# Rebalancing of the dt capping between engines, timing of the expert-weight split, expert register loads, and an Activation reorder

A Trainium2 kernel in raw Bass, reviewed for correctness before it was run.

## The reference

~~~python
import numpy as np
import jax
import jax.numpy as jnp
def _softmax(x, axis=-1):
    return jax.nn.softmax(x, axis=axis)
def _gelu(x):
    return jax.nn.gelu(x, approximate=True)
def _silu(x):
    return jax.nn.silu(x)
def _sigmoid(x):
    return jax.nn.sigmoid(x)
def _layernorm(x, axis=-1, eps=1e-05):
    m = jnp.mean(x, axis=axis, keepdims=True)
    v = jnp.var(x, axis=axis, keepdims=True)
    return (x - m) / jnp.sqrt(v + eps)
def _scatter_add(tgt, idx, src, axis=0):
    return tgt.at[idx].add(src)
def _segment_sum(src, seg, n):
    return jax.ops.segment_sum(src, seg, n)
kernel_name = 'mk_early_fusion_embed_d1_tok_img1024_r4_af8871'
def setup_inputs(seed: int=0):
    np.random.seed(seed)
    _w = jnp.asarray
    def _rec_inputs():
        import jax
        import jax.numpy as jnp
        _rk = jax.random.key(seed)
        x = -0.00016672 + 0.999947 * jax.random.normal(jax.random.fold_in(_rk, 1), (32, 96, 96, 3), jnp.float32)
        x_txt = jax.random.randint(jax.random.fold_in(_rk, 51), (32, 32), 0, 250, jnp.int32)
        return (x, x_txt)
    x, x_txt = _rec_inputs()
    def _L0_tok_setup():
        import jax, jax.numpy as jnp
        import numpy as np
        P = 16
        E = 256
        def patchify(images, patch_size):
            B, H, W, C = images.shape
            hp, wp = (H // patch_size, W // patch_size)
            x = images.reshape(B, hp, patch_size, wp, patch_size, C)
            x = x.transpose(0, 1, 3, 2, 4, 5)
            return x.reshape(B, hp * wp, patch_size * patch_size * C)
        key = jax.random.key(seed)
        k_img, k_w, k_b, k_pos = jax.random.split(key, 4)
        B, H, W, C = (64, 96, 96, 3)
        patch_dim = P * P * C
        patch_count = H // P * (W // P)
        images = jax.random.normal(k_img, (B, H, W, C), dtype=jnp.float32)
        W_proj = jax.random.normal(k_w, (E, patch_dim), dtype=jnp.float32) * patch_dim ** (-0.5)
        b_proj = jax.random.normal(k_b, (E,), dtype=jnp.float32) * 0.02
        pos_emb = jax.random.normal(k_pos, (patch_count, E), dtype=jnp.float32) * 0.02
        return {'images': images, 'W_proj': W_proj, 'b_proj': b_proj, 'pos_emb': pos_emb}
    _L0_tok_all = _L0_tok_setup()
    _L0_tok_in = {k: v for k, v in _L0_tok_all.items() if k in ('W_proj', 'b_proj', 'pos_emb')}
    del _L0_tok_all
    def _L0_txt_setup():
        import math
        import jax, jax.numpy as jnp
        import numpy as np
        PAD_IDX = 1
        SEP_ID = 4
        STARTPOS = 1025
        BSZ, SEQ_LEN, EMBED_DIM = (32, 1024, 256)
        def _build_table(num_cons, dim, padding_idx, startpos):
            half = dim // 2
            freqs = jnp.exp(jnp.arange(half, dtype=jnp.float32) * -(math.log(10000.0) / (half - 1)))
            ang = jnp.arange(startpos, startpos + num_cons, dtype=jnp.float32)[:, None] * freqs[None, :]
            tab = jnp.concatenate([jnp.sin(ang), jnp.cos(ang)], axis=1)
            return tab.at[padding_idx].set(0.0)
        def _positions(tokens):
            L = tokens.shape[1]
            valid = jnp.cumprod((tokens != PAD_IDX).astype(jnp.int32), axis=1).astype(bool)
            j = jnp.arange(L, dtype=jnp.int32)
            sep_j = jnp.where(tokens == SEP_ID, j, 0)
            last_sep = jax.lax.associative_scan(jnp.maximum, sep_j, axis=1)
            pos = j - last_sep + 2
            return jnp.where(valid, pos, 1)
        key = jax.random.key(seed)
        tokens = jax.random.randint(key, (BSZ, SEQ_LEN), 0, 250, dtype=jnp.int64)
        num_cons = PAD_IDX + 1 + SEQ_LEN
        weights = _build_table(num_cons, EMBED_DIM, PAD_IDX, STARTPOS)
        return {'input': tokens, 'weights': weights}
    _L0_txt_all = _L0_txt_setup()
    _L0_txt_in = {k: v for k, v in _L0_txt_all.items() if k in ('weights',)}
    del _L0_txt_all
    def _L0_attn_setup():
        import jax, jax.numpy as jnp
        import numpy as np
        D_MODEL = 256
        HIDDEN = 512
        D_STATE = 16
        KERN = 3
        BATCH = 2
        SEQ = 512
        def _layernorm(x, g, b, eps=1e-05):
            m = jnp.mean(x, axis=-1, keepdims=True)
            v = jnp.var(x, axis=-1, keepdims=True)
            return (x - m) * jax.lax.rsqrt(v + eps) * g + b
        key = jax.random.key(seed)
        ks = jax.random.split(key, 10)
        w_scale = 0.02
        return {'x': jax.random.normal(ks[0], (BATCH, SEQ, D_MODEL), jnp.float32), 'W_x': jax.random.normal(ks[1], (HIDDEN, D_MODEL), jnp.float32) * w_scale, 'b_x': jnp.zeros((HIDDEN,), jnp.float32), 'W_g': jax.random.normal(ks[2], (HIDDEN, D_MODEL), jnp.float32) * w_scale, 'b_g': jnp.zeros((HIDDEN,), jnp.float32), 'conv_w': jax.random.normal(ks[3], (HIDDEN, 1, KERN), jnp.float32) * 0.3, 'conv_b': jnp.zeros((HIDDEN,), jnp.float32), 'A_raw': jax.random.normal(ks[4], (HIDDEN, D_STATE), jnp.float32), 'B_ssm': jax.random.normal(ks[5], (HIDDEN, D_STATE), jnp.float32), 'C_ssm': jax.random.normal(ks[6], (HIDDEN, D_STATE), jnp.float32), 'W_dt': jax.random.normal(ks[7], (HIDDEN, D_MODEL), jnp.float32) * w_scale, 'b_dt': jnp.zeros((HIDDEN,), jnp.float32), 'W_out': jax.random.normal(ks[8], (D_MODEL, HIDDEN), jnp.float32) * w_scale, 'b_out': jnp.zeros((D_MODEL,), jnp.float32), 'ln_g': jnp.ones((D_MODEL,), jnp.float32), 'ln_b': jnp.zeros((D_MODEL,), jnp.float32)}
    _L0_attn_all = _L0_attn_setup()
    _L0_attn_in = {k: v for k, v in _L0_attn_all.items() if k in ('W_x', 'b_x', 'W_g', 'b_g', 'conv_w', 'conv_b', 'A_raw', 'B_ssm', 'C_ssm', 'W_dt', 'b_dt', 'W_out', 'b_out', 'ln_g', 'ln_b')}
    del _L0_attn_all
    def _L0_ffn_setup():
        import jax, jax.numpy as jnp
        import numpy as np
        EPS_LN = 1e-05
        EPS_GATE = 1e-08
        def layer_norm(x, gamma, beta):
            mu = jnp.mean(x, axis=-1, keepdims=True)
            var = jnp.mean(jnp.square(x - mu), axis=-1, keepdims=True)
            return (x - mu) * jax.lax.rsqrt(var + EPS_LN) * gamma + beta
        key = jax.random.key(seed)
        ks = jax.random.split(key, 8)
        B, S, D, E, H = (4, 1024, 256, 4, 512)
        s_in = 1.0 / np.sqrt(D)
        s_h = 1.0 / np.sqrt(H)
        return {'h': jax.random.normal(ks[0], (B, S, D), dtype=jnp.float32), 'router_w': jax.random.uniform(ks[1], (E, D), jnp.float32, -s_in, s_in), 'rn_g': jnp.ones((D,), jnp.float32), 'rn_b': jnp.zeros((D,), jnp.float32), 'w1': jax.random.uniform(ks[2], (E, D, H), jnp.float32, -s_in, s_in), 'ln_g': jnp.ones((E, H), jnp.float32), 'ln_b': jnp.zeros((E, H), jnp.float32), 'w2': jax.random.uniform(ks[3], (E, H, D), jnp.float32, -s_h, s_h), 'on_g': jnp.ones((D,), jnp.float32), 'on_b': jnp.zeros((D,), jnp.float32)}
    _L0_ffn_all = _L0_ffn_setup()
    _L0_ffn_in = {k: v for k, v in _L0_ffn_all.items() if k in ('router_w', 'rn_g', 'rn_b', 'w1', 'ln_g', 'ln_b', 'w2', 'on_g', 'on_b')}
    del _L0_ffn_all
    return {'x': x, 'x_txt': x_txt, 'L0_tok_W_proj': _L0_tok_in['W_proj'], 'L0_tok_b_proj': _L0_tok_in['b_proj'], 'L0_tok_pos_emb': _L0_tok_in['pos_emb'], 'L0_txt_weights': _L0_txt_in['weights'], 'L0_attn_W_x': _L0_attn_in['W_x'], 'L0_attn_b_x': _L0_attn_in['b_x'], 'L0_attn_W_g': _L0_attn_in['W_g'], 'L0_attn_b_g': _L0_attn_in['b_g'], 'L0_attn_conv_w': _L0_attn_in['conv_w'], 'L0_attn_conv_b': _L0_attn_in['conv_b'], 'L0_attn_A_raw': _L0_attn_in['A_raw'], 'L0_attn_B_ssm': _L0_attn_in['B_ssm'], 'L0_attn_C_ssm': _L0_attn_in['C_ssm'], 'L0_attn_W_dt': _L0_attn_in['W_dt'], 'L0_attn_b_dt': _L0_attn_in['b_dt'], 'L0_attn_W_out': _L0_attn_in['W_out'], 'L0_attn_b_out': _L0_attn_in['b_out'], 'L0_attn_ln_g': _L0_attn_in['ln_g'], 'L0_attn_ln_b': _L0_attn_in['ln_b'], 'L0_ffn_router_w': _L0_ffn_in['router_w'], 'L0_ffn_rn_g': _L0_ffn_in['rn_g'], 'L0_ffn_rn_b': _L0_ffn_in['rn_b'], 'L0_ffn_w1': _L0_ffn_in['w1'], 'L0_ffn_ln_g': _L0_ffn_in['ln_g'], 'L0_ffn_ln_b': _L0_ffn_in['ln_b'], 'L0_ffn_w2': _L0_ffn_in['w2'], 'L0_ffn_on_g': _L0_ffn_in['on_g'], 'L0_ffn_on_b': _L0_ffn_in['on_b']}
def reference(x, x_txt, L0_tok_W_proj, L0_tok_b_proj, L0_tok_pos_emb, L0_txt_weights, L0_attn_W_x, L0_attn_b_x, L0_attn_W_g, L0_attn_b_g, L0_attn_conv_w, L0_attn_conv_b, L0_attn_A_raw, L0_attn_B_ssm, L0_attn_C_ssm, L0_attn_W_dt, L0_attn_b_dt, L0_attn_W_out, L0_attn_b_out, L0_attn_ln_g, L0_attn_ln_b, L0_ffn_router_w, L0_ffn_rn_g, L0_ffn_rn_b, L0_ffn_w1, L0_ffn_ln_g, L0_ffn_ln_b, L0_ffn_w2, L0_ffn_on_g, L0_ffn_on_b):
    import jax
    import jax.numpy as jnp
    def _L0_tok_ref(images, W_proj, b_proj, pos_emb):
        import jax, jax.numpy as jnp
        import numpy as np
        P = 16
        E = 256
        def patchify(images, patch_size):
            B, H, W, C = images.shape
            hp, wp = (H // patch_size, W // patch_size)
            x = images.reshape(B, hp, patch_size, wp, patch_size, C)
            x = x.transpose(0, 1, 3, 2, 4, 5)
            return x.reshape(B, hp * wp, patch_size * patch_size * C)
        patches = patchify(images, P)
        out = jnp.einsum('bnd,ed->bne', patches, W_proj) + b_proj + pos_emb[None, :, :]
        return out
    def _L0_txt_ref(input, weights):
        import math
        import jax, jax.numpy as jnp
        import numpy as np
        PAD_IDX = 1
        SEP_ID = 4
        STARTPOS = 1025
        BSZ, SEQ_LEN, EMBED_DIM = (32, 1024, 256)
        def _build_table(num_cons, dim, padding_idx, startpos):
            half = dim // 2
            freqs = jnp.exp(jnp.arange(half, dtype=jnp.float32) * -(math.log(10000.0) / (half - 1)))
            ang = jnp.arange(startpos, startpos + num_cons, dtype=jnp.float32)[:, None] * freqs[None, :]
            tab = jnp.concatenate([jnp.sin(ang), jnp.cos(ang)], axis=1)
            return tab.at[padding_idx].set(0.0)
        def _positions(tokens):
            L = tokens.shape[1]
            valid = jnp.cumprod((tokens != PAD_IDX).astype(jnp.int32), axis=1).astype(bool)
            j = jnp.arange(L, dtype=jnp.int32)
            sep_j = jnp.where(tokens == SEP_ID, j, 0)
            last_sep = jax.lax.associative_scan(jnp.maximum, sep_j, axis=1)
            pos = j - last_sep + 2
            return jnp.where(valid, pos, 1)
        pos = _positions(input)
        return jnp.take(weights, pos, axis=0)
    def _L0_attn_ref(x, W_x, b_x, W_g, b_g, conv_w, conv_b, A_raw, B_ssm, C_ssm, W_dt, b_dt, W_out, b_out, ln_g, ln_b):
        import jax, jax.numpy as jnp
        import numpy as np
        D_MODEL = 256
        HIDDEN = 512
        D_STATE = 16
        KERN = 3
        BATCH = 2
        SEQ = 512
        def _layernorm(x, g, b, eps=1e-05):
            m = jnp.mean(x, axis=-1, keepdims=True)
            v = jnp.var(x, axis=-1, keepdims=True)
            return (x - m) * jax.lax.rsqrt(v + eps) * g + b
        u = jnp.einsum('bld,hd->blh', x, W_x) + b_x
        g = jax.nn.sigmoid(jnp.einsum('bld,hd->blh', x, W_g) + b_g)
        pad = conv_w.shape[-1] // 2
        h = jax.lax.conv_general_dilated(jnp.transpose(u, (0, 2, 1)), conv_w, window_strides=(1,), padding=[(pad, pad)], feature_group_count=conv_w.shape[0], dimension_numbers=('NCH', 'OIH', 'NCH')) + conv_b[None, :, None]
        h = jnp.transpose(h, (0, 2, 1))
        u = u * g + h * (1.0 - g)
        dt = jax.nn.softplus(jnp.einsum('bld,hd->blh', x, W_dt) + b_dt).mean(axis=(0, 1))
        dt = jnp.clip(dt, 0.001, 2.0)
        A = -jax.nn.softplus(A_raw)
        A_d = jnp.exp(A * dt[:, None])
        B_d = (A_d - 1.0) / (A + 1e-06) * B_ssm
        Bsz, L, H = u.shape
        S = A_d.shape[1]
        def step(carry, u_t):
            new = A_d[None] * carry + B_d[None] * u_t[:, :, None]
            y_t = jnp.einsum('bhs,hs->bh', new, C_ssm)
            return (new, y_t)
        init = jnp.zeros((Bsz, H, S), dtype=u.dtype)
        _, ys = jax.lax.scan(step, init, jnp.transpose(u, (1, 0, 2)))
        y = jnp.transpose(ys, (1, 0, 2))
        out = jnp.einsum('blh,dh->bld', y, W_out) + b_out
        return _layernorm(x + out, ln_g, ln_b)
    def _L0_ffn_ref(h, router_w, rn_g, rn_b, w1, ln_g, ln_b, w2, on_g, on_b):
        import jax, jax.numpy as jnp
        import numpy as np
        EPS_LN = 1e-05
        EPS_GATE = 1e-08
        def layer_norm(x, gamma, beta):
            mu = jnp.mean(x, axis=-1, keepdims=True)
            var = jnp.mean(jnp.square(x - mu), axis=-1, keepdims=True)
            return (x - mu) * jax.lax.rsqrt(var + EPS_LN) * gamma + beta
        D = h.shape[-1]
        h_norm = layer_norm(h, rn_g, rn_b)
        g = jax.nn.softmax(jnp.einsum('bsd,ed->bse', h_norm, router_w), axis=-1)
        top2_w, top2_idx = jax.lax.top_k(g, 2)
        top2_w = top2_w / (jnp.sum(top2_w, axis=-1, keepdims=True) + EPS_GATE)
        hid = jnp.einsum('bsd,edh->bseh', h, w1)
        hid = jax.nn.relu(layer_norm(hid, ln_g, ln_b))
        expert_out = jnp.einsum('bseh,ehd->bsed', hid, w2)
        idx = jnp.broadcast_to(top2_idx[..., None], top2_idx.shape + (D,))
        top2_out = jnp.take_along_axis(expert_out, idx, axis=-2)
        out = jnp.sum(top2_out * top2_w[..., None], axis=-2)
        return layer_norm(out, on_g, on_b)
    h = _L0_tok_ref(x, L0_tok_W_proj, L0_tok_b_proj, L0_tok_pos_emb)
    h = jnp.concatenate([h, _L0_txt_ref(x_txt, L0_txt_weights)], axis=1)
    h = h + _L0_attn_ref(_layernorm(h, axis=-1), L0_attn_W_x, L0_attn_b_x, L0_attn_W_g, L0_attn_b_g, L0_attn_conv_w, L0_attn_conv_b, L0_attn_A_raw, L0_attn_B_ssm, L0_attn_C_ssm, L0_attn_W_dt, L0_attn_b_dt, L0_attn_W_out, L0_attn_b_out, L0_attn_ln_g, L0_attn_ln_b)
    h = h + _L0_ffn_ref(_layernorm(h, axis=-1), L0_ffn_router_w, L0_ffn_rn_g, L0_ffn_rn_b, L0_ffn_w1, L0_ffn_ln_g, L0_ffn_ln_b, L0_ffn_w2, L0_ffn_on_g, L0_ffn_on_b)
    return h
_drawn_inputs = setup_inputs
def setup_inputs(seed=0):
    import zlib
    import numpy as np
    out = dict(_drawn_inputs(seed))
    spreads = {'L0_attn_b_x': (0.0, 0.1),
     'L0_attn_b_g': (0.0, 0.1),
     'L0_attn_conv_b': (0.0, 0.1),
     'L0_attn_b_dt': (0.0, 0.1),
     'L0_attn_b_out': (0.0, 0.1),
     'L0_attn_ln_g': (1.0, 0.2),
     'L0_attn_ln_b': (0.0, 0.1),
     'L0_ffn_rn_g': (1.0, 0.2),
     'L0_ffn_rn_b': (0.0, 0.1),
     'L0_ffn_ln_g': (1.0, 0.2),
     'L0_ffn_ln_b': (0.0, 0.1),
     'L0_ffn_on_g': (1.0, 0.2),
     'L0_ffn_on_b': (0.0, 0.1)}
    factors = {}
    for name, (base, spread) in spreads.items():
        noise = np.random.default_rng([zlib.crc32(name.encode()), seed]).standard_normal(out[name].shape)
        drawn = base * np.exp(spread * noise) if base else spread * noise
        out[name] = jnp.asarray(drawn.astype(out[name].dtype))
    for name, factor in factors.items():
        out[name] = (out[name] * factor).astype(out[name].dtype)
    return out
~~~

## The kernel before

This version passed the check below.

Parts that the change does not touch are left out, as marked.

~~~python
from contextlib import ExitStack
import concourse.bass as bass
from concourse import mybir
F32 = mybir.dt.float32
F32R = mybir.dt.float32r
I32 = mybir.dt.int32
U32 = mybir.dt.uint32
ALU = mybir.AluOpType
ACT = mybir.ActivationFunctionType
AX = mybir.AxisListType.X
P = 128
def build_kernel(nc, ins, out):
    B, IMG, _, CH = ins["x"].shape
    LT = ins["x_txt"].shape[1]
    D, PD = ins["L0_tok_W_proj"].shape
    PS = 16
    HP = IMG // PS
    LI = HP * HP
    L = LI + LT
    H, S = ins["L0_attn_A_raw"].shape
    E, _, HF = ins["L0_ffn_w1"].shape
    N = L * B
    NT = N // P
    TPT = P // B
    EARLY, LATEST = range(0, 2), range(15, NT)
    PARTS = [range(2, 9), range(9, 15)]
    NTI = LI // TPT
    DC, HC = D // P, H // P
    EPS = 1e-5
    BLOCKS = [(n, min(512, N - n)) for n in range(0, N, 512)]
    NB = len(BLOCKS)
    GB = B // 2
    ROWS = GB * HP
    CK = PD // P
    KT = CK // 2
    PWC = PS * CH
    NH0 = NT - NTI
    QN, QH = 16, H // HC // 16
    QC = QH * HC
    NBLK = [(2 * P * len(t) + E * (P - 1)) // P for t in PARTS]
    FIRST = [0, NBLK[0]]
    STRIDE = [len(t) + 1 for t in PARTS]
    NONE = [E * n for n in STRIDE]
    NK = sum(NBLK)
    TAB = (max(NBLK) + 3) // 4 * 4
    DEEP = 8
    FILL = 11
    FILLS = sum((n + FILL) // FILL for n in NONE)
    DX = D + 2
    LR = (L + 15) // 16 * 16
    stack = ExitStack()
    with stack:
        def sb(name, shape, dt=F32):
            return stack.enter_context(nc.sbuf_tensor(name, shape, dt))
        sems = {}
        def sem(name):
            if name not in sems:
                sems[name] = stack.enter_context(nc.semaphore(name))
# ... lines 59 to 144 left out
        TOP = nc.sbuf_usable_end
# ... lines 146 to 149 left out
        WT = place(R2, R3, *[(f"WT{w}_{v}", [P, DC, H], F32R) for w in ("dt", "x", "g") for v in ("hi", "lo")])
        WT = [WT[0:2], WT[2:4], WT[4:6]]
        AUX = R1 + size(NT, D) + size(NT, DX)
# ... lines 153 to 159 left out
        RAW = AUX + size(HC, D) + size(2, D) + size(D)
        assert AUX + size(HC, D) + size(2, D) + size(D) <= R2 + 2 * size(DC, H) and RAW + size(E, DC, HF) <= R3
        w1raw = at("w1raw", [P, E, DC, HF], RAW)
        XI, pT_lo1, pT_hi, WpT_hi, WpT_lo, Wpr, Wr0, Wr1, Wr2 = place(
# ... lines 164 to 188 left out
        TOEP = [0, 1, 2, 3, 0, 1, 2, 3, 0, 1, 2, 4, 5, 6, 7, 0]
        toep_use = lambda q: TOEP[:q].count(TOEP[q]) + 1
        hr, ysd, wd = place(R5, R6, ("hr", [P, 3, HC, P]), ("ysd", [P, len(EARLY), E, D]),
                            ("wd", [P, len(EARLY) + len(LATEST), E]))
# ... lines 193 to 207 left out
        h0d = nc.dram_tensor("h0_spill", [NT, P, D], F32).ap()
        xsd = [nc.dram_tensor(f"sorted_x{p}", [(NONE[p] + 1) * P, DX], F32).ap() for p in range(2)]
        yd = nc.dram_tensor("expert_y", [2 * N + NK * P, D], F32).ap()
        kpd = nc.dram_tensor("ssm_kernels", [QN, LR + L - 1, QC], F32).ap()
        bank = [stack.enter_context(nc.psum_tensor(f"bank{i}", [P, 512], F32)) for i in range(8)]
# ... lines 213 to 220 left out
        def vecs(name):
            first = 0
            for n in VECS:
                count = rows(n).shape[0]
                if n == name:
                    return first, count
                first += count
        VECS = ["L0_attn_b_x", "L0_attn_b_g", "L0_attn_b_dt", "L0_attn_conv_b", "L0_ffn_rn_g", "L0_ffn_rn_b",
                "L0_ffn_ln_g", "L0_ffn_ln_b"]
        NV = sum(rows(n).shape[0] for n in VECS)
        bx0, bg0, bdt0, cb0, rng0, rnb0, lng0, lnb0 = (vecs(n)[0] for n in VECS)
        state = lambda n: ins[n].rearrange("(c p) s -> p c s", p=P)
        TILE_ORDER = list(range(NTI, NT)) + list(range(NTI))
        BLOCK_ORDER = [3, 4, 0, 1, 2]
# ... lines 235 to 238 left out
        PREP = [("pos", 0), ("pos", 1)] + [("wp", c) for c in range(0, CK, 2)]
        IMAGES = [("img", half, g, wp) for g in range(2) for wp in range(HP) for half in range(2)]
        WEIGHTS = [("w", w, dc) for w in range(3) for dc in range(DC)]
        A_RING = PREP + IMAGES + [("vec",)] + WEIGHTS
        A_STEPS = [("ring", q) for q in range(len(PREP))]
        ahead = list(range(len(PREP), len(A_RING)))
        for k in range(NT + 3):
            A_STEPS += [(f"a{s + 1}", TILE_ORDER[k - s]) for s in (3, 2, 1, 0) if 0 <= k - s < NT]
            count = 3 if k < NH0 else 1
            A_STEPS += [("ring", q) for q in ahead[:count]]
            ahead = ahead[count:]
            if k in (NT, NT + 1):
                A_STEPS.append(("dt", k - NT))
        assert not ahead
        FB = [list(range(i, min(i + 2, NT))) for i in range(0, NT, 2)]
        part_of = lambda i: int(i >= PARTS[1].start)
        block_part = lambda k: int(k >= FIRST[1])
        local = lambda i: i - PARTS[part_of(i)].start
        two = lambda i: i < PARTS[1].start
        TOKENS = [range(0, PARTS[1].start), range(PARTS[1].start, NT)]
        dense_of = lambda t: t if t < len(EARLY) else len(EARLY) + t - LATEST.start
        BLK = ([("early", t, e) for t in EARLY for e in range(E)] + [("sorted", k) for k in range(NK)]
               + [("late", t, e) for t in LATEST for e in range(E)])
        sort_of = lambda i: BLK[i][1]
        block_of = lambda k: len(EARLY) * E + k
        new_rows = lambda i: BLK[i][0] == "sorted" or BLK[i][2] == 0
        rows_of = lambda i: sum(1 for n in range(i + 1) if new_rows(n)) - 1
        turned_rows = lambda i: sum(1 for n in range(i + 1) if new_rows(n) and BLK[n][0] != "early")
        last_user = lambda r: max(n for n in range(len(BLK)) if rows_of(n) == r)
        stage_of = lambda i: 0 if BLK[i][0] == "early" else 3 if BLK[i][0] == "late" else 1 + block_part(sort_of(i))
        STAGE0 = [next((n for n in range(len(BLK)) if stage_of(n) == g), 0) for g in range(4)]
        turn_bank = lambda i: 3 if BLK[i][0] == "early" else 3 + i % 2
        second_bank = lambda i: (4, 6, 5 + i % 2, 5 + i % 2)[stage_of(i)]
        def before_in(bank_of, i):
            return max((n for n in range(i) if bank_of(n) == bank_of(i)), default=-1)
        sorted_tiles = lambda g: range(max(RG[g].start, PARTS[0].start), min(RG[g].stop, PARTS[1].stop))
        aside = lambda i: i > PARTS[1].start and i % 2
        out_bank = lambda i: 5 + i % 2 if two(i) else 5
        RANK0 = D + 5 * E
        TOTAL0 = RANK0 + 5 * E
        RG = [range(0, 4), range(4, 9), range(9, 13), range(13, NT)]
        group_of = lambda i: next(g for g, ts in enumerate(RG) if i in ts)
        PART0_GROUPS = 2
        router_bank = lambda g: bank[0] if g < PART0_GROUPS and g % 2 else bank[7]
        BY_TILE = ["h0in", "yT", "xb", "h0b", "out", "x2T", "lgm", "gat", "fin"]
        BY_GROUP = ["lg", "sel", "rank"]
        BY_PART = ["table", "rel", "wts"]
        BLOCKWISE = ["load", "b1", "b2", "rs", "b3", "b4", "regs"]
        NAMES = {
            "pe": dict(y="yT", o="out", x="x2T", l="lgm", r="rank", g="regs", a="b1", b="b2", c="b3", d="b4"),
            "act": dict(h="xb", y="yT", x="x2T", p="ln1a", q="h1a", s="x2", k="c1w", m="c1s", n="c2", t="wts", a="b1", b="b2", e="rs", c="b3", d="b4"),
            "pool": dict(h="h0b", s="scat", f="h1b", n="c2", t="table", a="b1", d="b4"),
            "sp": dict(h="h0in", l="load", g="gat", f="fin"),
            "dve": dict(o="out", p="ln1a", u="ln1b", q="h1a", s="x2", k="c1", n="c2", l="lg", v="sel", r="rank", t="table", z="rel", j="wts", a="b1", b="b2", e="rs", d="b4"),
        }
        STEPS = {
            "pe": (
                "yyooyyooyyooyxyoolxybolxybolxylxxlorxlyxlolxxylcbocrdybobcdxlgdycblobdcbydcxgoaxlycdlodcrbadxaba"
                "cbdglaxcbxladcbacdxbldablacbcadbcradcbdacbgdgadcbabcdabacdcbdacbcabdcabadcbdabdcabdccabdcdababcd"
                "adcbadcbdadcbcabddcacbabdabcadcbdcdabcbddcbcbdbcbcddcbdcbdcdcdd"
            ),
            "act": (
                "nyyhhhhypynqnypyhhsynyqpahxnshxyqphhayxsqxpyxhxsxyhqxsbxbeyephcbxeydcqshbhdcbexyepdcbtehbdceyqsx"
                "dcphaxybdceqdcsabapeadcxbkbexacaebeqcxbmsacebaxeabcaebceabcectbacbeeacabebaceacbecbaecabecabceab"
                "ebacecbaeabcecbeacakbcembkaebccakbaemeccbabeeamcabebcaebccaecbaebcbeeccbebekbckmecbekmcbcbenekcm"
                "ckmnnnm"
            ),
            "pool": (
                "nhhhhfhhnfhhhhhfsshshhsssfnshfhtaanfshaaafanssdadaaasddfdsadaaadfdadsadtadaddaaaddaddaddaaddadda"
                "adddadadadadddnnnn"
            ),
            "sp": (
                "hhhhhhhhhhhhhhhhllhllllllllllllllllllllllfllggglglgfgllflgffflfgfggggffgfffffff"
            ),
            "dve": (
                "oopuoqopsuoqopusaoqopsaouqsoplvuoqrsbbeoeplvbueorqbsteboepzbuqeboejbsopuaeqlovsrbaepauabbekadebe"
                "qdasbdenabedabalevbezdabradetbdbeadeabadbeeadjbadebeadbaebadedabebdebadaebdebaeddabkaebnadebkedd"
                "abaedkdnbbeaeadbebaedabnddebaedbdbededbaebebdekbkdednbdebnedkdkndndkn"
            ),
        }
        def there(who, kind, i):
            if kind in ("load", "regs") or (who == "pool" and kind in ("b1", "b4")):
                return BLK[i][0] == "sorted" and (kind != "regs" or (sort_of(i) - FIRST[block_part(sort_of(i))]) % 8 == 0)
            if kind == "b4" and who in ("act", "dve"):
                return (BLK[i][0] == "early") == (who == "act")
            if kind == "b1":
                return new_rows(i) and (who != "pe" or BLK[i][0] != "early")
            if kind in ("scat", "gat"):
                return PARTS[0].start <= i < PARTS[1].stop
            return True
        def instances(who, kind):
            count = len(BLK) if kind in BLOCKWISE else NT if kind in BY_TILE + ["scat"] else len(RG) if kind in BY_GROUP else E if kind == "w1s" else 2 if kind in BY_PART else len(FB)
            return iter([i for i in range(count) if there(who, kind, i)])
        def order(who):
            left = {kind: instances(who, kind) for kind in NAMES[who].values()}
            return [(NAMES[who][step], next(left[NAMES[who][step]])) for step in STEPS[who]]
        EXP_CAP = 2.3538526683702e17
        dt_bank = lambda q: (4, 5, 6, 7, 4, 5, 6, 7, 0, 1, 2, 3, 4, 5, 6, 7, 0, 2, 4, 5)[q]
        DVE_CAPS = range(2 * HC)
        POOL_CAPS = [q for q in range(HC * NB) if q not in DVE_CAPS]
        AHEAD = 4
        SV = 2 * QN // HC
        turns = lambda j: [("uT", j, k) for k in range(B // 4)]
        proj = lambda j, nbs: [("proj", j, nb) for nb in nbs]
        ssm = lambda a, b: [("ssm", v) for v in range(a, b)]
        def woven(j, nbs):
            v0 = SV * (j - 2)
            return [s for nb in nbs for s in proj(j, [nb]) + ssm(v0 + min(2 * nb, SV), v0 + min(2 * nb + 2, SV))]
        LATE = 2 * SV
        SPLIT_AT = {4 * SV - 6: (0, 1), 4 * SV - 4: (2, 3)}
        C_STEPS = (proj(1, range(NB)) + turns(0) + [("kT",)] + proj(2, range(NB)) + ssm(0, 4) + turns(1)
                   + ssm(4, SV) + woven(3, range(0, 2)) + turns(2) + woven(3, range(2, NB)) + [("wo", 0), ("wo", 1)]
                   + ssm(LATE, LATE + 4) + [("rw",)]
                   + [s for k in range(4) for s in turns(3)[2 * k:2 * k + 2] + ssm(LATE + 4 + k, LATE + 5 + k)]
                   + [("cbc",)] + ssm(LATE + 8, 4 * SV))
        C_RING = [s for s in C_STEPS if s[0] not in ("proj", "ssm")]
        quads = lambda a: a.rearrange("p (m q) -> p q m", q=HC)
        def reached(nb, lag):
            n0, w = BLOCKS[nb]
            return max(0, n0 - lag * B), (N if nb == NB - 1 else n0 + w - lag * B)
        def c_reader(q):
            kind = C_RING[q][0]
            turn = kind == "uT" and (C_RING[q][1] < HC - 1 or C_RING[q][2] % 2 == 0)
            return "act" if kind == "wo" or turn else "dve"
        def y_reader(v):
            return "dve" if v >= LATE and v % 2 else "act"
        def y_read(v):
            who = y_reader(v)
            return who, sum(y_reader(k) == who for k in range(v + 1))
        def c_read(q):
            who = c_reader(q)
# ... lines 370 to 388 left out
        def log1p(act, q):
            w = BLOCKS[BLOCK_ORDER[q // HC]][1]
            if q in DVE_CAPS:
                act.wait_ge(sem("dt_exp"), q + 1)
            else:
# ... lines 394 to 405 left out
        def turned(eng, step, who):
# ... lines 407 to 411 left out
            if j >= 2:
                eng.wait_ge(sem("ssm_mm"), SV * (j - 1))
            dst = U2[:, j % 2, :, 4 * k:4 * k + 4]
            src = bank[4 + q % 2][0:L, :].rearrange("p (b h) -> p h b", b=4)
# ... lines 416 to 423 left out
        def _(sp):
# ... lines 425 to 454 left out
            for p in range(2):
                for n0 in range(0, NONE[p] + 1, FILL):
                    n = min(FILL, NONE[p] + 1 - n0)
                    sp.dma_start(xsd[p][n0 * P:(n0 + n) * P, :].rearrange("(n q) d -> q n d", q=P),
                                 zpad[:].rearrange("q (o d) -> q o d", o=1).broadcast_to([P, n, DX])).then_inc(
# ... lines 460 to 465 left out
            for q in range(QN):
# ... lines 467 to 470 left out
                elif TOEP[q] == 4:
                    sp.wait_ge(sem("g_mm"), HC * NB)
                src = bass.AP(kpd.tensor, kpd.offset + q * (LR + L - 1) * QC, [[QC, LR], [1, L * QC]])
                sp.dma_start(Tb[TOEP[q]][:].rearrange("s t c -> s (t c)"), src).then_inc(sem(f"toep_in{TOEP[q]}"), 16)
                if q == 3:
                    sp.wait_ge(sem("dt_mm"), HC * NB)
                    sp.wait_ge(sem("small_in"), 80)
                    sp.dma_start(rwt[:], ins["L0_ffn_router_w"]).then_inc(sem("small_in"), 16)
# ... lines 479 to 485 left out
            for kind, i in order("sp"):
# ... lines 487 to 494 left out
                elif kind == "load":
                    m = sort_of(i)
                    p = block_part(m)
                    k = p * TAB + m - FIRST[p]
                    if m == FIRST[p]:
                        sp.wait_ge(sem("past"), E * (p + 1))
                        sp.wait_ge(sem("scattered"), 32 * (PARTS[p].stop - PARTS[0].start))
# ... lines 502 to 522 left out
        def _(pool):
# ... lines 524 to 569 left out
            for q in POOL_CAPS:
                w = BLOCKS[BLOCK_ORDER[q // HC]][1]
                pool.wait_ge(sem("dt_exp"), q + 1)
                pool.tensor_scalar(spt[:, q % 6, 0:w], spt[:, q % 6, 0:w], EXP_CAP, None, ALU.min).then_inc(
                    sem("exp_capped"), 1)
            pool.wait_ge(sem("kernel_sum"), HC)
# ... lines 576 to 593 left out
            for kind, i in order("pool"):
# ... lines 595 to 639 left out
                elif kind == "b1":
# ... lines 641 to 647 left out
                    link(pool.tensor_scalar(toidf[:], ids[:, 1:2], ebk[:, m:m + 1], ids[:, 0:1], ALU.is_equal, ALU.add))
                    pool.tensor_scalar(toid[:, m % 8:m % 8 + 1], toidf[:], spare[:, m:m + 1], None, ALU.min).then_inc(sem("toid"), 1)
                elif kind == "b4":
                    m = sort_of(i)
# ... lines 652 to 656 left out
        def _(pe):
            def project_dt(q):
# ... lines 659 to 664 left out
                elif dt_bank(q) < 4:
                    pe.wait_ge(sem("v_init"), NB)
                    pe.wait_ge(sem("gate"), NB)
                elif q >= 2:
                    pe.wait_ge(sem("xT"), NT)
# ... lines 670 to 675 left out
                mm.then_inc(sem("dt_mm"), 1)
            def warm(ps, count):
                for _ in range(count):
                    pe.matmul(ps[:], busy[:, 0:P], busy[:], start=True, stop=True)
# ... lines 680 to 755 left out
            def project(j, nb, kinds="ug"):
                n0, w = BLOCKS[nb]
                c = j * NB + nb
                for wt, first, done, read in ((1, 0, "u_mm", "v_init"), (2, 2, "g_mm", "gate")):
# ... lines 760 to 763 left out
                    held = [k for k in range(HC * NB) if dt_bank(k) == first + c % 2]
                    if c >= NB and held:
                        pe.wait_ge(sem("dt_read"), held[-1] + 1)
                    for dc in range(DC):
# ... lines 768 to 773 left out
            pe.wait_ge(sem("a_read"), len(A_RING))
            for nb in range(NB):
                pe.wait_ge(sem("xT"), ready_tiles(nb))
                project(0, nb)
            def idle(ps, count):
                for _ in range(count):
                    pe.matmul(ps[:], WT[0][0][:, 0, 0:P], WT[0][0][:, 0, :], start=True, stop=True)
            for q in range(AHEAD, HC * NB):
                project_dt(q)
            for step in C_STEPS:
                if step == ("proj", 1, 2):
                    project(1, 2, "u")
                    project(1, 3, "u")
                    pe.wait_ge(sem("dt_read"), HC * NB)
                    idle(bank[4], 14)
                    project(1, 2, "g")
# ... lines 790 to 793 left out
                if step[0] == "ssm":
                    v = step[1]
                    q, j, r = v // 2, v // SV, v % SV
                    if v % SV == 0:
                        for who in (("act",) if j < HC - 1 else ("act", "dve")):
                            last = max(k for k, s in enumerate(C_RING) if s[0:2] == ("uT", j) and c_reader(k) == who)
                            pe.wait_ge(sem(f"c_read_{who}"), c_read(last)[1])
                    pe.wait_ge(sem(f"toep_in{TOEP[q]}"), 16 * toep_use(q))
# ... lines 802 to 813 left out
                if ring == 0:
                    pe.wait_ge(sem("dt_read"), HC * NB)
                if ring >= 2:
                    who, n = c_read(ring - 2)
# ... lines 818 to 823 left out
                elif step[0] == "uT":
                    _, j, k = step
                    pe.wait_ge(sem("mixed"), NB * (j + 1))
                    for b in range(4 * k, 4 * k + 4):
                        mm = pe.transpose(ps[0:L, (b % 4) * P:(b % 4 + 1) * P],
# ... lines 829 to 844 left out
                mm.then_inc(sem("c_ps"), 1)
            pe.wait_ge(sem("v_init"), HC * NB)
            pe.wait_ge(sem("gate"), HC * NB)
            for q in (len(C_RING) - 2, len(C_RING) - 1):
                who, n = c_read(q)
                pe.wait_ge(sem(f"c_read_{who}"), n)
            def fill(ps, count):
                for _ in range(count):
                    pe.matmul(ps[:], w1_hi[:, 0, 0, 0:P], w1_hi[:, 0, 0, :], start=True, stop=True)
            expert = {}
            def of_expert(i, w, c):
                if BLK[i][0] == "sorted":
                    return w[:, bass.ds(expert[sort_of(i)], 1), c, :].rearrange("p o n -> p (o n)")
                return w[:, BLK[i][2], c, :]
            for kind, i in order("pe"):
# ... lines 860 to 882 left out
                elif kind == "x2T":
                    pe.wait_ge(sem("x2"), i + 1)
                    if i >= 1:
                        pe.wait_ge(sem("x2T"), i)
                        pe.wait_ge(sem("bT"), min(i, len(EARLY)))
                    g = group_of(i)
                    if i == RG[g][0]:
# ... lines 890 to 898 left out
                        pe.wait_ge(sem("router"), 1 + 2 * DC)
                    if i in EARLY:
                        pe.wait_ge(sem("bT"), i + 1)
                    g = group_of(i)
                    c0 = D + (i - RG[g][0]) * E
                    pl = router_bank(g)[:, c0:c0 + E]
                    for dc in range(DC):
                        mm = pe.matmul(pl, xT2[:, dc, :], rg[:, dc, :], start=(dc == 0), stop=(dc == DC - 1))
                    mm.then_inc(sem("logit_mm"), 1)
                elif kind == "rank":
                    ts, ps, w = sorted_tiles(i), router_bank(i), len(sorted_tiles(i)) * E
                    pe.wait_ge(sem("chosen"), 3 * i + 1)
                    if i == 0:
                        pe.wait_ge(sem("sort_consts"), 10)
                    own = chosen[:, ts.start:ts.stop, :].rearrange("p t e -> p (t e)")
                    pe.matmul(ps[:, RANK0:RANK0 + w], tri[:], own, start=True, stop=True)
                    mm = pe.matmul(ps[:, TOTAL0:TOTAL0 + w], onem[:], own, start=True, stop=True)
                    mm.then_inc(sem("rank_mm"), 1)
                elif kind == "regs":
                    m = sort_of(i)
                    p = block_part(m)
                    count = min(8, FIRST[p] + NBLK[p] - m)
                    k = p * TAB + m - FIRST[p]
                    pe.wait_ge(sem("past"), E * (p + 1))
                    ids = [pe.alloc_register(f"expert{m + n}") for n in range(count)]
                    pe.reg_load(ids, etab[0:1, k:k + count])
                    for n in range(count):
                        expert[m + n] = pe.snap(ids[n], min_val=0, max_val=E - 1)
                elif kind == "b1":
                    if BLK[i][0] == "sorted":
                        m = sort_of(i)
                        if m == 0:
                            pe.wait_ge(sem("slot"), PART0_GROUPS)
                        pe.wait_ge(sem(f"xg_in{m % 4}"), 16 * (m // 4 + 1))
                        source = xg[:, m % 4, 0:D]
                    else:
                        pe.wait_ge(sem("x2"), BLK[i][1] + 1)
                        source = x2s[:, BLK[i][1], 0:D]
                    pe.wait_ge(sem("bT"), rows_of(i))
                    for dc in range(DC):
                        mm = pe.transpose(bank[0][:, dc * P:(dc + 1) * P], source[:, dc * P:(dc + 1) * P], ident[:])
                    mm.then_inc(sem("bT_ps"), 1)
                elif kind == "b2":
                    pe.wait_ge(sem("bT"), rows_of(i) + 1)
                    pe.wait_ge(sem("w1_split"), E if BLK[i][0] == "sorted" else BLK[i][2] + 1)
                    if i >= 2:
                        pe.wait_ge(sem("hn"), i - 1)
# ... lines 946 to 950 left out
                elif kind == "b3":
                    pe.wait_ge(sem("hn"), i + 1)
                    if before_in(turn_bank, i) >= 0:
                        pe.wait_ge(sem("hr"), before_in(turn_bank, i) + 1)
                    if BLK[i] == ("sorted", 0) or BLK[i] == ("sorted", 1):
                        pe.wait_ge(sem("yo"), len(EARLY) * E)
                    for c in range(HC):
                        mm = pe.transpose(bank[turn_bank(i)][:, c * P:(c + 1) * P], hn[:, i % 2, c * P:(c + 1) * P], ident[:])
                    mm.then_inc(sem("hT_ps"), 1)
                elif kind == "b4":
                    pe.wait_ge(sem("hr"), i + 1)
                    if i == 0:
                        pe.wait_ge(sem("w2_in"), 48)
                    if BLK[i] == ("sorted", 0):
                        pe.wait_ge(sem("r1"), PARTS[1].start)
                    if BLK[i] == ("sorted", FIRST[1]):
                        pe.wait_ge(sem("r1"), NT)
                    if before_in(second_bank, i) >= 0:
# ... lines 969 to 974 left out
        def _(act):
# ... lines 976 to 987 left out
            for step in A_STEPS:
# ... lines 989 to 1017 left out
                elif kind == "a4":
                    act.wait_ge(sem("xT_ps"), m + 1)
                    copy(xT_hi[:, :, i * P:(i + 1) * P], bank[6 + m % 2][:, 0:D].rearrange("p (c n) -> p c n", c=DC)
                         ).then_inc(sem("xT_hi"), 1)
            def u_parts(j, nb):
                n0, w = BLOCKS[nb]
                c = j * NB + nb
                act.wait_ge(sem("u_mm"), c + 1)
                if j >= 2:
                    act.wait_ge(sem("mixed"), NB * (j - 1))
                copy_b(act, ur[:, j % 2, B + n0:B + n0 + w], bank[c % 2][:, 0:w], vec[:, bx0 + j:bx0 + j + 1])
                if j >= 2:
# ... lines 1030 to 1032 left out
            def gate(j, nb):
                n0, w = BLOCKS[nb]
                c = j * NB + nb
                act.wait_ge(sem("g_mm"), c + 1)
                act.activation(gb[j % 2][:, n0:n0 + w], bank[2 + c % 2][:, 0:w], ACT.Sigmoid, bias=nbg[:, j:j + 1],
                               scale=-1.0).then_inc(sem("gate"), 1)
            def time_steps(first, end):
                act.preload_act_table_set("natural_log_exp_and_others")
                for q in range(first, end):
                    w, j = BLOCKS[BLOCK_ORDER[q // HC]][1], q % HC
                    if q in DVE_CAPS:
                        act.wait_ge(sem("dt_capped"), DVE_CAPS.index(q) + 1)
                        act.activation(spt[:, q % 6, 0:w], spt[:, q % 6, 0:w], ACT.Exp).then_inc(sem("dt_exp"), 1)
                    else:
                        act.wait_ge(sem("dt_mm"), q + 1)
                        act.wait_ge(sem("dt_read"), q - 5)
                        act.activation(spt[:, q % 6, 0:w], bank[dt_bank(q)][:, 0:w], ACT.Exp,
                                       bias=vec[:, bdt0 + j:bdt0 + j + 1]).then_inc(sem("dt_exp"), 1)
                    if first < q <= 2 * HC:
                        log1p(act, q - 1)
                    elif q >= 2 * HC + 2:
                        log1p(act, q - 2)
                if end > 2 * HC:
                    log1p(act, end - 2)
                log1p(act, end - 1)
            time_steps(0, AHEAD)
            act.wait_ge(sem("a_ps"), len(A_RING))
            act.wait_ge(sem("conv_consts"), 6)
            for nb in range(NB):
                u_parts(0, nb)
                gate(0, nb)
            time_steps(AHEAD, HC * NB)
            act.wait_ge(sem("adt"), 1)
            act.activation(wmix[:], adt[:], ACT.Exp).then_inc(sem("a_exp"), 1)
            u_parts(1, 0)
            u_parts(1, 1)
            for j in range(HC):
                act.wait_ge(sem("adt"), j + 2)
                act.activation(Eb[:, j], Eb[:, j], ACT.Exp).then_inc(sem("powers"), 1)
            for step in C_STEPS:
                if step[0] == "proj":
                    _, j, nb = step
                    if (j, nb) not in ((1, 0), (1, 1)):
                        u_parts(j, nb)
                    gate(j, nb)
                    if (j, nb) == (HC - 1, NB - 1):
                        for e in range(E):
                            act.dma_start(w1raw[:, e], ins["L0_ffn_w1"][e].rearrange("(c p) h -> p c h", p=P)).then_inc(
                                sem("experts_in"), 16)
                elif step[0] == "uT":
                    turned(act, step, "act")
                elif step[0] == "wo":
                    q, k = C_RING.index(step), step[1]
                    act.wait_ge(sem("c_ps"), q + 1)
                    copy(Wo[:, 2 * k:2 * k + 2, :].rearrange("p j d -> p (j d)"), bank[4 + q % 2][:]).then_inc(
                        sem("c_read_act"), 1)
                elif step[0] == "ssm" and y_reader(step[1]) == "act":
                    v = step[1]
                    act.wait_ge(sem("ssm_mm"), v + 1)
                    copy(y[:, 4 * v:4 * v + 4, :].rearrange("p k t -> p (k t)"), bank[6 + v % 2][:, 0:4 * L]).then_inc(
                        sem("y_act"), 1)
                    if v in SPLIT_AT:
                        act.wait_ge(sem("experts_in"), 16 * E)
                        for e in SPLIT_AT[v]:
                            copy(w1_hi[:, e], w1raw[:, e]).then_inc(sem("w1_hi"), 1)
            act.wait_ge(sem("conv_consts"), 1)
            for kind, i in order("act"):
# ... lines 1100 to 1161 left out
                elif kind == "b3":
                    act.wait_ge(sem("hT_ps"), i + 1)
                    if BLK[i][0] == "sorted":
                        act.wait_ge(sem("gsel"), block_part(sort_of(i)) + 1)
                        gain, shift = gsel[:, sort_of(i), 0], gsel[:, sort_of(i), 1]
                    else:
                        gain, shift = (vec[:, v + BLK[i][2] * HC:v + (BLK[i][2] + 1) * HC] for v in (lng0, lnb0))
# ... lines 1169 to 1206 left out
        def _(dve):
# ... lines 1208 to 1237 left out
            dve.wait_ge(sem("araw_in"), 16)
            dve.tensor_scalar(atmp[:], araw[:], 40.0, None, ALU.min).then_inc(sem("a_capped"), 1)
            dve.wait_ge(sem("rows_zeroed"), 6)
            dve.wait_ge(sem("pos_in"), 32)
# ... lines 1242 to 1312 left out
            def taps(j, nb):
                c, (a, b) = j * NB + nb, reached(nb, 1)
                dve.wait_ge(sem("v_init"), c + 1)
                u, v = ur[:, j % 2], hb[:, j % 2, a:b]
                link(dve.scalar_tensor_tensor(v, u[:, a:b], ncw[:, j, 0:1], v, ALU.mult, ALU.add))
                link(dve.scalar_tensor_tensor(v, u[:, 2 * B + a:2 * B + b], ncw[:, j, 2:3], v, ALU.mult, ALU.add))
            def mix(j, nb):
                c, (a, b) = j * NB + nb, reached(nb, 1)
                dve.wait_ge(sem("gate"), c + 1)
                u, v = ur[:, j % 2], hb[:, j % 2, a:b]
                link(dve.tensor_tensor(v, v, gb[j % 2][:, a:b], ALU.mult))
                dve.tensor_tensor(v, u[:, B + a:B + b], v, ALU.subtract).then_inc(sem("mixed"), 1)
            def convolve(j, nb):
                taps(j, nb)
                mix(j, nb)
            def capped(q):
                w, j = BLOCKS[BLOCK_ORDER[q // HC]][1], q % HC
                dve.wait_ge(sem("dt_mm"), q + 1)
                dve.tensor_scalar(spt[:, q % 6, 0:w], bank[dt_bank(q)][:, 0:w], vec[:, bdt0 + j:bdt0 + j + 1], 40.0,
                                  ALU.add, ALU.min).then_inc(sem("dt_capped"), 1)
            def taken(k):
                w, j = BLOCKS[BLOCK_ORDER[k // HC]][1], k % HC
                dve.wait_ge(sem("dt_ln"), k + 1)
# ... lines 1336 to 1344 left out
                link(dve.tensor_scalar(winv[:], amat[:], 1e-6, None, ALU.add))
                link(dve.reciprocal(winv[:], winv[:]))
            for q in range(AHEAD):
                capped(q)
                if q >= 2:
                    taken(q - 2)
            taken(AHEAD - 2)
            taken(AHEAD - 1)
            decay_consts()
            convolve(0, 0)
            convolve(0, 1)
            for q in range(AHEAD, 2 * HC):
                capped(q)
            taps(0, 2)
            taken(4)
            taken(5)
            mix(0, 2)
            taken(6)
            taken(7)
            taps(0, 3)
            taken(8)
            mix(0, 3)
            taken(9)
            taken(10)
            convolve(0, 4)
            for q in range(11, HC * NB):
                taken(q)
            dve.wait_ge(sem("dt_read"), HC * NB)
            link(dve.reduce_sum(dt1[:], dts[:], AX))
            link(dve.tensor_scalar(dtc[:], dt1[:], 1.0 / N, 0.001, ALU.mult, ALU.max))
            link(dve.tensor_scalar(dt1[:], dtc[:], 2.0, None, ALU.min))
            dve.tensor_tensor(adt[:], amat[:], dt1[:].rearrange("p (c o) -> p c o", o=1).broadcast_to([P, HC, S]),
                              ALU.mult).then_inc(sem("adt"), 1)
            h0_out(dve)
            dve.wait_ge(sem("zrow_stored"), 64)
            dve.wait_ge(sem("adt"), 1)
            dve.wait_ge(sem("consts"), 6)
            for j in range(HC):
                dve.tensor_tensor(Eb[:, j], adt[:, j].rearrange("p (o s) -> p o s", o=1).broadcast_to([P, L, S]),
                                  kio[:].rearrange("p (k o) -> p k o", o=1).broadcast_to([P, L, S]),
                                  ALU.mult).then_inc(sem("adt"), 1)
            def kernel_sum(j):
                if j == 0:
                    dve.wait_ge(sem("a_exp"), 3)
                    link(dve.scalar_tensor_tensor(wmix[:], wmix[:], 1.0, winv[:], ALU.subtract, ALU.mult))
                    link(dve.tensor_tensor(wmix[:], wmix[:], bcs[:, 0], ALU.mult))
                    link(dve.tensor_tensor(wmix[:], wmix[:], bcs[:, 1], ALU.mult))
# ... lines 1392 to 1397 left out
            for step in C_STEPS:
# ... lines 1399 to 1422 left out
                elif step[0] == "cbc":
# ... lines 1424 to 1432 left out
                    dve.scalar_tensor_tensor(bo_hl[0:2], bo_hl[0:2].bitcast(F32), mA[:], bo, ALU.mult, ALU.add).then_inc(
                        sem("router"), 1)
                elif step[0] == "ssm" and y_reader(step[1]) == "dve":
                    v = step[1]
                    dve.wait_ge(sem("ssm_mm"), v + 1)
                    dve.tensor_copy(y[:, 4 * v:4 * v + 4, :].rearrange("p k t -> p (k t)"), bank[6 + v % 2][:, 0:4 * L]).then_inc(
                        sem("y_dve"), 1)
                    for e in SPLIT_AT.get(v - 1, ()):
                        dve.wait_ge(sem("w1_hi"), e + 1)
                        dve.tensor_tensor(w1_lo[:, e], w1raw[:, e], w1_hi[:, e].bitcast(F32), ALU.subtract).then_inc(
# ... lines 1443 to 1670 left out
def kernel(**inputs):
# ... lines 1672 to 1676 left out
    for name, value in inputs.items():
        a = _np.ascontiguousarray(value)
        arrays[f"in_{name}_dram"] = a
        ins[name] = nc.dram_tensor(f"in_{name}_dram", a.shape, mybir.dt.from_np(a.dtype), kind="ExternalInput").ap()
    batch, seq = inputs["x"].shape[0], 36 + inputs["x_txt"].shape[1]
    out = nc.dram_tensor("out_0_dram", (batch, seq, inputs["L0_tok_W_proj"].shape[0]), F32, kind="ExternalOutput").ap()
# ... lines 1683 to 1686 left out
~~~

## The change

The change shortens several waits on the critical path. Three of the dt clamps (q = 11, 14, 17) move from Pool, after the exponential, to Vector, before it, so that Pool stops being the slow stage of the softplus pipeline. Expert ids are loaded into PE registers nine at a time, two loads per part instead of three and two, with the first load placed just before the first sorted block. The split of `w1` into high and low parts moves two state-space steps later, and Activation takes `u_parts(1, 0)` before it waits for `adt`.

~~~diff
--- before.py
+++ after.py
@@ -292,11 +292,11 @@
             "dve": dict(o="out", p="ln1a", u="ln1b", q="h1a", s="x2", k="c1", n="c2", l="lg", v="sel", r="rank", t="table", z="rel", j="wts", a="b1", b="b2", e="rs", d="b4"),
         }
         STEPS = {
             "pe": (
-                "yyooyyooyyooyxyoolxybolxybolxylxxlorxlyxlolxxylcbocrdybobcdxlgdycblobdcbydcxgoaxlycdlodcrbadxaba"
-                "cbdglaxcbxladcbacdxbldablacbcadbcradcbdacbgdgadcbabcdabacdcbdacbcabdcabadcbdabdcabdccabdcdababcd"
-                "adcbadcbdadcbcabddcacbabdabcadcbdcdabcbddcbcbdbcbcddcbdcbdcdcdd"
+                "yyooyyooyyooyxyoolxybolxybolxylxxlorxlyxlolxxylcbocrdybobcdxldycblobdcbydcxgoaxlycdlodcrbadxabac"
+                "bdglaxcbxladcbacdxbldablacbcadbcradcbdacbgdgadcbabcdabacdcbdacbcabdcabadcbdabdcabdccabdcdababcda"
+                "dcbadcbdadcbcabddcacbabdabcadcbdcdabcbddcbcbdbcbcddcbdcbdcdcdd"
             ),
             "act": (
                 "nyyhhhhypynqnypyhhsynyqpahxnshxyqphhayxsqxpyxhxsxyhqxsbxbeyephcbxeydcqshbhdcbexyepdcbtehbdceyqsx"
                 "dcphaxybdceqdcsabapeadcxbkbexacaebeqcxbmsacebaxeabcaebceabcectbacbeeacabebaceacbecbaecabecabceab"
@@ -317,9 +317,9 @@
             ),
         }
         def there(who, kind, i):
             if kind in ("load", "regs") or (who == "pool" and kind in ("b1", "b4")):
-                return BLK[i][0] == "sorted" and (kind != "regs" or (sort_of(i) - FIRST[block_part(sort_of(i))]) % 8 == 0)
+                return BLK[i][0] == "sorted" and (kind != "regs" or (sort_of(i) - FIRST[block_part(sort_of(i))]) % 9 == 0)
             if kind == "b4" and who in ("act", "dve"):
                 return (BLK[i][0] == "early") == (who == "act")
             if kind == "b1":
                 return new_rows(i) and (who != "pe" or BLK[i][0] != "early")
@@ -333,9 +333,9 @@
             left = {kind: instances(who, kind) for kind in NAMES[who].values()}
             return [(NAMES[who][step], next(left[NAMES[who][step]])) for step in STEPS[who]]
         EXP_CAP = 2.3538526683702e17
         dt_bank = lambda q: (4, 5, 6, 7, 4, 5, 6, 7, 0, 1, 2, 3, 4, 5, 6, 7, 0, 2, 4, 5)[q]
-        DVE_CAPS = range(2 * HC)
+        DVE_CAPS = [*range(2 * HC), 11, 14, 17]
         POOL_CAPS = [q for q in range(HC * NB) if q not in DVE_CAPS]
         AHEAD = 4
         SV = 2 * QN // HC
         turns = lambda j: [("uT", j, k) for k in range(B // 4)]
@@ -344,9 +344,9 @@
         def woven(j, nbs):
             v0 = SV * (j - 2)
             return [s for nb in nbs for s in proj(j, [nb]) + ssm(v0 + min(2 * nb, SV), v0 + min(2 * nb + 2, SV))]
         LATE = 2 * SV
-        SPLIT_AT = {4 * SV - 6: (0, 1), 4 * SV - 4: (2, 3)}
+        SPLIT_AT = {4 * SV - 4: (0, 1), 4 * SV - 2: (2, 3)}
         C_STEPS = (proj(1, range(NB)) + turns(0) + [("kT",)] + proj(2, range(NB)) + ssm(0, 4) + turns(1)
                    + ssm(4, SV) + woven(3, range(0, 2)) + turns(2) + woven(3, range(2, NB)) + [("wo", 0), ("wo", 1)]
                    + ssm(LATE, LATE + 4) + [("rw",)]
                    + [s for k in range(4) for s in turns(3)[2 * k:2 * k + 2] + ssm(LATE + 4 + k, LATE + 5 + k)]
@@ -916,9 +916,9 @@
                     mm.then_inc(sem("rank_mm"), 1)
                 elif kind == "regs":
                     m = sort_of(i)
                     p = block_part(m)
-                    count = min(8, FIRST[p] + NBLK[p] - m)
+                    count = min(9, FIRST[p] + NBLK[p] - m)
                     k = p * TAB + m - FIRST[p]
                     pe.wait_ge(sem("past"), E * (p + 1))
                     ids = [pe.alloc_register(f"expert{m + n}") for n in range(count)]
                     pe.reg_load(ids, etab[0:1, k:k + count])
@@ -1061,11 +1061,11 @@
             for nb in range(NB):
                 u_parts(0, nb)
                 gate(0, nb)
             time_steps(AHEAD, HC * NB)
+            u_parts(1, 0)
             act.wait_ge(sem("adt"), 1)
             act.activation(wmix[:], adt[:], ACT.Exp).then_inc(sem("a_exp"), 1)
-            u_parts(1, 0)
             u_parts(1, 1)
             for j in range(HC):
                 act.wait_ge(sem("adt"), j + 2)
                 act.activation(Eb[:, j], Eb[:, j], ACT.Exp).then_inc(sem("powers"), 1)
@@ -1362,13 +1362,18 @@
             taken(6)
             taken(7)
             taps(0, 3)
             taken(8)
+            capped(11)
             mix(0, 3)
             taken(9)
             taken(10)
+            capped(14)
             convolve(0, 4)
-            for q in range(11, HC * NB):
+            taken(11)
+            taken(12)
+            capped(17)
+            for q in range(13, HC * NB):
                 taken(q)
             dve.wait_ge(sem("dt_read"), HC * NB)
             link(dve.reduce_sum(dt1[:], dts[:], AX))
             link(dve.tensor_scalar(dtc[:], dt1[:], 1.0 / N, 0.001, ALU.mult, ALU.max))
~~~

## The check

The check is the build for the chip, then a run in the instruction-level simulator with its race detector on. The run must end, and the outputs must be finite and agree with the reference within bounds. The ways it can end:

A. it passes
B. a data race: two accesses to the same memory (SBUF, PSUM or DRAM) that nothing orders, a PSUM bank conflict among them
C. a semaphore race: a wait that different increments can meet, or an increment or clear that is not ordered with a wait and can change what the wait sees
D. deadlock or hang: instructions wait on each other for ever, whether the build finds the cycle, the simulator stops, or the run times out
E. NaN or inf turns up in an output or on the way
F. wrong values: finite, but they differ from the reference by more than the check allows
G. a read of memory that was never written or still holds another tile's data, or an access out of bounds
H. the build refuses the kernel: no space, an operand or instruction that the hardware rules do not allow, or a check of the builder such as low-precision accumulation
I. the chip stops the program with an error

## The review, before the run

The shapes give NT = 17, HC = 4, NB = 5, so there are 20 dt steps. NBLK = [17, 15], FIRST = [0, 17], TAB = 20, SV = 8.

**dt capping, semaphores.** Vector runs `capped` in the order 0..7, 11, 14, 17. `DVE_CAPS.index(q) + 1` gives 9, 10, 11 for the new three, which matches the order of the `dt_capped` increments. `POOL_CAPS` becomes 8, 9, 10, 12, 13, 15, 16, 18, 19. The Pool branch of `log1p` is not shown. It must count by position in that list; a count by `q - 2 * HC` would wait for 12 of 9 increments. The visible code uses `.index` for the twin case.

**dt capping, cycles.**
- `capped(11)` follows `taken(8)`, which needs `log1p(8)`. Activation issues that in iteration 10, before its wait for `capped(11)`.
- `capped(14)` follows `taken(10)`, which needs `log1p(10)` from iteration 12.
- `capped(17)` follows `taken(12)`, which needs `log1p(12)` from iteration 14.
- The earlier users of banks for q = 12..17 are 4, 5, 6, 7, 8 and 10, all processed ahead of the cap that needs them.
- Exp(18) needs `dt_read` 13, that is `taken(12)`, which precedes nothing it waits for.

No cycle appears.

**spt ring of six.** `capped(11)` and `capped(17)` use slot 5, and `capped(14)` uses slot 2. The earlier users are 5, 11 and 8, and each `taken` comes first in Vector's program. For 5 and 8 a linked `mix` lies between. For 11 only `taken(12)` lies between, so this is a same-engine write after read ordered by the in-order queue alone. That should be accepted, since the hazard the notes measure is read after write.

**Banks.** q = 11, 14, 17 sit in banks 3, 6, 2. `project` waits on `dt_read` up to `held[-1] + 1` before banks 2 and 3 are rewritten. The ring waits for all 20 reads, and the state-space outputs in bank 6 follow it. All three widths are 512. Clamping at 40 before exp equals `EXP_CAP` after it.

**Registers.** Loads now start at m = 0, 9, 17, 26 with counts 9, 8, 9, 6. The PE string has four `g` left, matching four instances. The first `g` comes after early blocks b2 0..7 and before block 8, so `expert[0]` exists. The second comes after block 10 (m = 2), ahead of m = 9. The third and fourth come after block 18 (m = 10), ahead of m = 17 and 26. Table columns read are 0..16 and 20..34. Total registers stay 32. Whether one `reg_load` takes nine is not shown; eight was the earlier maximum. Dropping the early `past` wait loosens PE, but the visible bank reuse has its own waits (`slot`, `yo`, `r1`).

**Activation reorder.** `u_parts(1, 0)` needs `u_mm` 6. PE reaches that after all dt products and `dt_read` 10, none of which needs the exp of `adt`. It writes the second half of `ur` and `hb`. That is safe unless those bytes overlay `spt`, which is unlikely because the first halves are written while `spt` is live.

**w1 split: least trusted.** The keys are now 28 and 30, both read by Activation. Vector looks up `v - 1` at 29 and 31, both its own steps, so all four experts are split. `w1_hi` counts 1..4 still match `e + 1`.

Ordering got weaker in two ways. `w1_lo` for experts 2 and 3 now follows the last `y_dve` increment, so a later writer over `w1raw` that leaned on the y count would lose its cover. `fill` on PE reads `w1_hi[:, 0]`, and y(28) no longer implies that it is written, though y(30) still does. b2 itself waits on `w1_split`. The visible placement shows no tile put over `w1raw`, but part of the layout and the calls of `fill` are hidden.

Chances: A 0.71, B 0.10, C 0.02, D 0.05, E 0.01, F 0.02, G 0.02, H 0.06, I 0.01.

Forecast: A

## The result

The version failed with a data race.

~~~text
RaceCondition: Single-core race (core 0)
WRITE(spt_101) without proper synchronization with prior op READ(spt_101) which is DVE instruction #191, but this WRITE is only synchronized with DVE instructions through #189.
Prior Instruction I-8039 : DVE TensorScalarPtr wait:S[dt_read]>=10 out=[dt.float32@spj_102_set+512:[[1024, 128], [1, 512]], dt.float32@dts_set+17:[[20, 128], [1, 1]]] in=[dt.float32@bank3_set:[[512, 128], [1, 512]], dt.float32@vec_set+11:[[52, 128], [1, 1]], dt.float32@spt_101_set+2560:[[3072, 128], [1, 512]]] op0=AluOpType.add reverse0=False op1=AluOpType.max reverse1=False apply_transpose=False is_tensor_scalar_addr=False is_scalar_tensor_tensor=True is_tensor_tensor_scan=False negate_second_output=False  update:S[dt_read]++1
Current Instruction I-8044 : DVE TensorScalarPtr wait:S[dt_mm]>=18 out=[dt.float32@spt_101_set+2560:[[3072, 128], [1, 512]]] in=[dt.float32@bank2_set:[[512, 128], [1, 512]], dt.float32@vec_set+9:[[52, 128], [1, 1]], 40] op0=AluOpType.add reverse0=False op1=AluOpType.min reverse1=False apply_transpose=False is_tensor_scalar_addr=False is_scalar_tensor_tensor=False is_tensor_tensor_scan=False negate_second_output=False  update:S[dt_capped]++1
~~~

## The repair

A later version passed the same check. Against the failing version:

~~~diff
--- before.py
+++ after.py
@@ -1322,18 +1322,20 @@
                 u, v = ur[:, j % 2], hb[:, j % 2, a:b]
                 link(dve.tensor_tensor(v, v, gb[j % 2][:, a:b], ALU.mult))
                 dve.tensor_tensor(v, u[:, B + a:B + b], v, ALU.subtract).then_inc(sem("mixed"), 1)
             def convolve(j, nb):
                 taps(j, nb)
                 mix(j, nb)
             def capped(q):
                 w, j = BLOCKS[BLOCK_ORDER[q // HC]][1], q % HC
                 dve.wait_ge(sem("dt_mm"), q + 1)
+                if q >= 6:
+                    dve.wait_ge(sem("dt_read"), q - 5)
                 dve.tensor_scalar(spt[:, q % 6, 0:w], bank[dt_bank(q)][:, 0:w], vec[:, bdt0 + j:bdt0 + j + 1], 40.0,
                                   ALU.add, ALU.min).then_inc(sem("dt_capped"), 1)
             def taken(k):
                 w, j = BLOCKS[BLOCK_ORDER[k // HC]][1], k % HC
                 dve.wait_ge(sem("dt_ln"), k + 1)
                 if k >= 2:
                     dve.wait_ge(sem("dt_read"), k - 1)
                 dve.scalar_tensor_tensor(spj[:, k % 2, 0:w], bank[dt_bank(k)][:, 0:w], vec[:, bdt0 + j:bdt0 + j + 1],
                                          spt[:, k % 6, 0:w], ALU.add, ALU.max,
~~~

## Why

**The two instructions.** The prior instruction is `taken(11)`. Its wait is `dt_read` >= 10, which is `k - 1` for k = 11. It reads `bank3`, which is `dt_bank(11)`, and `spt` from offset 2560 = 5 × 512, which is slot 11 % 6 = 5. The current instruction is `capped(17)`. Its wait is `dt_mm` >= 18, it reads `bank2`, which is `dt_bank(17)`, and it writes `spt` slot 17 % 6 = 5. So the Vector engine overwrites a slot that its own earlier instruction reads. The detector finds no semaphore that says the read has finished.

**Where the order was lost.** Before the change, step 17 was in `POOL_CAPS`. The first writer of its slot was Activation's exponential, which stood behind `act.wait_ge(sem("dt_read"), q - 5)`. For q = 17 that waits for 12, which is exactly the increment of `taken(11)`.

`DVE_CAPS = [*range(2 * HC), 11, 14, 17]` moves the first write to `capped(17)` on Vector. In the failing version `capped` waits only for `dt_mm`, so the slot's release wait was left behind in the other branch.

**Why only q = 17.** `taken(k)` waits for `dt_read` >= k - 1, which proves that `taken(k - 2)` is complete. A cap is therefore covered if its slot's last reader lies at least two `taken` calls behind the latest one issued.

- `capped(6)` and `capped(7)` follow slot readers 0 and 1. The latest call is `taken(3)`, which proves reader 1. They are covered.
- `capped(11)` follows reader 5. The latest call is `taken(8)`, which proves reader 6. It is covered.
- `capped(14)` follows reader 8. The latest call is `taken(10)`, which proves reader 8 with nothing to spare.
- `capped(17)` follows reader 11. The latest call is `taken(12)`, which waits for 11 increments and proves only reader 10. It is one short.

The linked operations do not help at the last place. `convolve(0, 4)` stands before `taken(11)`, so nothing linked lies between the read and the write. This fits the numbers in the message. If `taken(11)` is #191, the unlinked subtract of `mix(0, 4)` is #190 and the linked multiply before it is #189. That numbering is an inference, since the body of `link` is not printed.

Waits on other engines do not close the gap either. `taken(12)` needs `dt_ln` 13, which Activation reaches in its iteration q = 14. By then its largest printed wait on `dt_read` is 8, from q = 13. For waits not printed, the message stands in: it credits nothing past #189.

**The repair.** The two added lines `if q >= 6:` and `dve.wait_ge(sem("dt_read"), q - 5)` put the release wait into `capped`. For q = 17 the wait is for 12, which is the increment of `taken(11)`. That call comes earlier in Vector's own order, so the wait can be met. For q = 6, 7, 11 and 14 the wait asks for 1, 2, 6 and 9, which earlier waits already guarantee.

This is a real ordering on the slot's last reader, of the same form as Activation's, and not a way round the detector. The repair has no other lines. The nine-wide register loads, the moved `SPLIT_AT`, the earlier `u_parts(1, 0)` and the other two moved caps all stay, and that version passes. None of them caused the failure.

**Not settled.** No run shows what `spt` held at the overlap. Moving `capped(17)` behind `taken(13)`, whose wait is for 12, would also supply the order. That is not run.

## On a chip

Nothing shown settles it. The Trainium skill's page on VectorE measures stale data for a same-engine read after write with no semaphore, and says that one intervening Vector op removes it; here the hazard is a write after a read, with `taken(12)` in between on what the skill calls a strict FIFO engine. Harm therefore looks unlikely, but no chip run or skill page rules it out for this case.

## The review in hindsight

The review reached the exact spot: "For 11 only `taken(12)` lies between, so this is a same-engine write after read ordered by the in-order queue alone." The step that went wrong is the next one: "That should be accepted, since the hazard the notes measure is read after write." It assumed without checking that the race detector credits Vector's program order.

Code printed with the repair argues against that, though the listing before the review leaves these lines out. `taken` waits on Vector's own semaphore, `dve.wait_ge(sem("dt_read"), k - 1)`, although its `spj[:, k % 2, 0:w]` was last written by Vector itself in `taken(k - 2)`. Such a wait would be idle if queue order were enough.

What the listing did show is that the branch that step 17 left carried `act.wait_ge(sem("dt_read"), q - 5)`, and the branch it joined had no counterpart. No printed wait on Vector supplied the 12 needed; the context of the repair shows that `taken(12)` waits for 11, one short. The review instead gave B 0.10 and put its least trust in the `w1` split, which the repaired version keeps unchanged.

## What to carry to other kernels

When a write into a ring moves from one engine to another, list the waits that guarded the old writer and check that the new one has each of them, above all the wait that frees the slot. The race detector in this run did not accept program order on one engine as ordering a write after an earlier read. For each reuse, compare the count that the last reader's increment gives with the largest count that the writer's own engine has already waited for; three moved caps looked alike here, and only the one that fell short by one failed.
